# A change to a kernel

A Trainium2 kernel in raw Bass. Each change is traced through the code before it is run; then its result is given, and at the end why.

## The inputs

From the reference program:

~~~python
kernel_name = 'mk_macaron_d2_jaxref_r8_6e0142'
~~~

The reference program's inputs, by name, type and shape:

~~~text
L0_attn_x: float32 [8, 256, 128]
L0_attn_ln_gamma: float32 [128]
L0_attn_ln_beta: float32 [128]
L0_attn_w_qkv: float32 [128, 3072]
L0_attn_w_out: float32 [1024, 128]
L0_attn_b_out: float32 [128]
L0_ffn_ew: float32 [6, 3]
L0_ffn_act_w: float32 [6]
L0_ffn_We: float32 [20, 128, 128]
L0_ffn_be: float32 [20, 128]
L0_ffn_Wq: float32 [6, 128, 128]
L0_ffn_Wk: float32 [6, 128, 128]
L0_ffn_Wv: float32 [6, 128, 128]
L0_ffn_Wo: float32 [6, 128, 128]
L0_ffn_ln_g: float32 [128]
L0_ffn_ln_b: float32 [128]
L1_attn_in_proj_w: float32 [512, 128]
L1_attn_conv1d_w: float32 [256, 1, 4]
L1_attn_conv1d_bias: float32 [256]
L1_attn_x_proj_w: float32 [96, 256]
L1_attn_dt_proj_w: float32 [256, 64]
L1_attn_dt_proj_b: float32 [256]
L1_attn_A_log: float32 [256, 16]
L1_attn_D: float32 [256]
L1_attn_conv1db_w: float32 [256, 1, 4]
L1_attn_conv1db_bias: float32 [256]
L1_attn_x_projb_w: float32 [96, 256]
L1_attn_dt_projb_w: float32 [256, 64]
L1_attn_dt_projb_b: float32 [256]
L1_attn_A_b_log: float32 [256, 16]
L1_attn_D_b: float32 [256]
L1_attn_out_proj_w: float32 [128, 256]
L1_attn_fft_conv_w: float32 [512, 512, 5]
L1_attn_fft_conv_b: float32 [512]
L1_ffn_gate_w: float32 [128, 8]
L1_ffn_w1: float32 [8, 128, 64]
L1_ffn_w2: float32 [8, 64, 128]
L1_ffn_w3: float32 [8, 128, 64]
~~~

## The kernel

This version passes the check below. Parts that the changes do not touch are left out, as marked.

~~~python
from contextlib import ExitStack
import numpy as np
import concourse.bass as bass
from concourse import mybir
F32 = mybir.dt.float32
ALU = mybir.AluOpType
ACT = mybir.ActivationFunctionType
AX = mybir.AxisListType
P = 128
D = 128
B, N = 8, 256
TOK = B * N
TT = TOK // P
NODES = 6
HEADS, DH = 8, 16
# ... lines 16 to 26 left out
class Kernel:
    def __init__(self, nc, d, ctx):
        self.nc, self.d, self.ctx, self.sems = nc, d, ctx, {}
        self.x = self.sb("x", [P, TT, D])
        self.xT = self.sb("xT", [P, TOK])
        self.ident = self.sb("ident", [P, P])
        self.eps = self.sb("eps", [P, 1])
        self.eps6 = self.sb("eps6", [P, 1])
# ... lines 35 to 38 left out
    def sb(self, name, shape, ctx=None, dt=F32):
        return (ctx or self.ctx).enter_context(self.nc.sbuf_tensor(f"sb_{name}", shape, dt))
    def psum(self, name, shape, ctx, dt=F32):
# ... lines 42 to 45 left out
    def sem(self, name, ctx):
        if id(ctx) not in self.sems:
            self.sems[id(ctx)] = []
            ctx.callback(self.clear, id(ctx))
        self.sems[id(ctx)].append(self.nc.alloc_semaphore(name=name))
        return self.sems[id(ctx)][-1]
class Front:
    def __init__(self, k, tag, ctx, banks, y, twice=False, affine=None):
# ... lines 54 to 56 left out
        self.sd_sb = k.sem(f"{tag}_n_sd_sb", ctx)
        self.rs_sb = k.sem(f"{tag}_n_rs_sb", ctx)
        self.y_sb = k.sem(f"{tag}_n_y_sb", ctx)
        self.tp_ps = k.sem(f"{tag}_n_tp_ps", ctx)
        self.xT_sb = k.sem(f"{tag}_n_xT_sb", ctx)
    def root(self):
        k = self.k
        k.nc.scalar.activation(k.sd[:, :], k.mv[:, :, 1], ACT.Sqrt, scale=self.scale, bias=self.eps[:, :]).then_inc(self.sd_sb, 1)
    def invert(self, dve):
        k = self.k
        dve.wait_ge(self.sd_sb, 1)
        k.nc.vector.reciprocal(k.rs[:, :], k.sd[:, :]).then_inc(self.rs_sb, 1)
        dve.wait_ge(self.rs_sb, 1)
# ... lines 70 to 83 left out
    def evacuate(self, act, pair):
# ... lines 85 to 90 left out
        else:
            k.nc.scalar.activation(dst, self.banks[pair], ACT.Copy).then_inc(self.xT_sb, 1)
BF16 = mybir.dt.bfloat16
RUNS = (3, 2, 1)
ROWS = sum(RUNS) * DH
MAXROWS = 3 * HEADS
class FfnWeights:
    def __init__(self, k, ctx):
        self.wq = k.sb("ffn_wq", [P, NODES, D], ctx)
        self.wk = k.sb("ffn_wk", [P, NODES, D], ctx)
        self.wv = k.sb("ffn_wv", [P, NODES, D], ctx)
        self.we = k.sb("ffn_we", [P, NODES, D], ctx)
        self.wo = k.sb("ffn_wo", [P, NODES, D], ctx)
        self.bq = k.sb("ffn_bq", [P, NODES], ctx)
        self.bk = k.sb("ffn_bk", [P, NODES], ctx)
# ... lines 106 to 129 stand in the diff
        kept = k.sem("prep_kept", ctx)
        bv_sb = k.sem("prep_bv_sb", ctx)
# ... lines 132 to 165 stand in the diff
            nc.vector.memset(k.eps[:, :], LN_EPS)
            nc.vector.memset(k.eps6[:, :], FFN_EPS)
            nc.vector.memset(k.eps2[:, :], LN_EPS * LN_EPS)
            dve.wait_ge(x_loaded, 16)
            for t in range(TT):
                nc.vector.bn_stats(stats[:, t, :], k.x[:, t, :]).then_inc(stats_sb, 1)
# ... lines 172 to 188 stand in the diff
            nc.vector.tensor_tensor(w.bq[:, :], pb[:, :, 0], ewq[:, :], ALU.mult)
            nc.vector.tensor_tensor(w.bk[:, :], pb[:, :, 1], ew[:, 1, :], ALU.mult)
            nc.vector.tensor_tensor(beq[:, :], be[:, 0, :], ew[:, 0, :], ALU.mult).then_inc(chain, 1)
            dve.wait_ge(bvo_ps, 1)
            nc.vector.tensor_tensor(bvo[:, :], ps[:, 7, 0:NODES], aw[:, :], ALU.mult).then_inc(chain, 1)
            dve.wait_ge(chain, 2)
            nc.vector.tensor_tensor(w.bo[:, :], bvo[:, :], beq[:, :], ALU.add)
ITEMS = NODES * B
SCORE_LAG, MAX_LAG, EXP_LAG, SUM_LAG, OUT_LAG = 2, 3, 4, 5, 6
TAIL_LAG = OUT_LAG + 1
STACKS = 5
class Item:
    def __init__(self, n):
        self.n = n
        self.c, self.b = divmod(n, B)
# ... lines 204 to 210 stand in the diff
        qf = k.sb(f"{tag}_qf", [P, 2, 2, N], ctx)
        parts = k.sb(f"{tag}_parts", [P, 2, 6, N], ctx, BF16)
        r1 = k.sb(f"{tag}_r1", [P, 2, N], ctx)
        stack = k.sb(f"{tag}_stack", [P, STACKS, 2, HEADS, N], ctx, BF16)
        scr = [nc.dram_tensor(f"{tag}_scr{i}", (6, P, N), BF16).ap() for i in range(2)]
        v = k.sb(f"{tag}_v", [P, 2, 2, HEADS, SLOT], ctx)
        mx = k.sb(f"{tag}_mx", [P, 2, 2, HEADS], ctx)
        nmx = k.sb(f"{tag}_nmx", [P, 2, HEADS], ctx)
        mr = k.sb(f"{tag}_mr", [P, 2, HEADS], ctx)
        mp = k.sb(f"{tag}_mp", [P, 2, 3, HEADS], ctx, BF16)
        mrow = k.sb(f"{tag}_mrow", [MAXROWS, 2, N], ctx, BF16)
# ... lines 222 to 229 left out
        mv6 = k.sb(f"{tag}_mv6", [P, B, 2, 2], ctx)
        sd6 = k.sb(f"{tag}_sd6", [P, B, 2], ctx)
# ... lines 232 to 236 left out
        act_bank = k.psum(f"{tag}_a", [P, 512], ctx)
        mix_bank = k.psum(f"{tag}_d", [P, 512], ctx)
        mrow_ps = act_bank[0:MAXROWS, N:N + N // 2].bitcast(BF16)
# ... lines 240 to 243 left out
        s = {n: k.sem(f"{tag}_{n}", ctx) for n in names}
        graph = ExitStack()
        block = graph.enter_context(nc.Block())
        steps = range(ITEMS + TAIL_LAG)
        front = Front(k, tag, ctx, [t_bank[i // 2][:, i % 2 * 2:i % 2 * 2 + 2, :].rearrange("p a n -> p (a n)") for i in range(B // 2)], ny)
        rooted = {3: range(0, 4), 5: range(4, 6), 6: range(6, 7), 7: range(7, 8)}
        added = {3: (0, 1), 4: (2, 3), 5: (4, 5), 6: (6,), 7: (7,)}
        def ending(step, lag):
            n = step - lag - (ITEMS - B)
            return n if 0 <= n < B else None
        def tokens(t, item):
            return t[:, item.b * N:(item.b + 1) * N]
        @block.sync
# ... lines 257 to 262 stand in the diff
                    sp.wait_ge(s["lo_sb"], f.n + 1)
                    if f.n >= 2:
                        sp.wait_ge(s["stack0"], 16 * len(RUNS) * (f.n - 1))
                        sp.wait_ge(s["stack1"], 16 * len(RUNS) * (f.n - 1))
                    sp.dma_start(out.rearrange("t p n -> p t n"), parts[:, f.two, :, :]).then_inc(s["scr_in"], 16)
                    sp.wait_ge(s["scr_in"], 16 * (f.n + 1))
                    for g in range(NG):
                        if f.n >= STACKS:
                            sp.wait_ge(s["st_ps"], 4 * (f.n - STACKS) + 2 * g + 2)
                        row = 0
                        for n in RUNS:
                            src = bass.AP(out.tensor, g * GROUP * N,
                                          [[HEADS * N, n * DH], [(6 - n) * P * N, 2], [N, GROUP], [1, N]])
                            sp.dma_start(stack[row:row + n * DH, f.n % STACKS, :, g * GROUP:(g + 1) * GROUP, :], src)\
                                .then_inc(s[f"stack{g}"], 16)
                            row += n * DH
        @block.tensor
        def _(pe):
            def scores(a, j):
                g, half, pair = j // 4, j // 2 % 2, j % 2
                if j % 4 == 0:
                    pe.wait_ge(s[f"stack{g}"], 16 * len(RUNS) * (a.n + 1))
                if a.n * 8 + j >= 2:
                    pe.wait_ge(s["mx_sb"], a.n * 8 + j - 1)
                if j == 1 and ending(a.n + SCORE_LAG, TAIL_LAG) is not None:
                    pe.wait_ge(s["ty_sb"], ending(a.n + SCORE_LAG, TAIL_LAG) + 1)
# ... lines 289 to 293 left out
            def scores_t(e, i):
                g, half = divmod(i, 2)
                if i == 0:
                    pe.wait_ge(s["m_in"], 16 * (e.n + 1))
# ... lines 298 to 303 left out
                for h in range(GROUP):
                    last = nc.tensor.matmul(t_bank[i % 2][:, h, :],
                                            stack[:, e.n % STACKS, 1, g * GROUP + h, half * P:(half + 1) * P],
                                            stack[:, e.n % STACKS, 0, g * GROUP + h, :], start=True, stop=True)
                last.then_inc(s["st_ps"], 1)
            def queries(f):
# ... lines 310 to 315 left out
                elif f.n:
                    pe.wait_ge(s["qf_sb"], f.n)
                src = node_sources(f.c)[0]
                for i, wt in enumerate((w.wq, w.wk)):
# ... lines 320 to 344 stand in the diff
                        last = nc.tensor.matmul(act_bank[:, half * P:(half + 1) * P],
                                                x[:, e.b * N + half * P:e.b * N + (half + 1) * P], w.wv[:, e.c, :],
                                                start=True, stop=True)
                    last.then_inc(s["v_ps"], 1)
            def context(u):
                e, m = (Item(x) if x < ITEMS else None for x in (u.n + 1, u.n + 2))
                pe.wait_ge(s["pt_sb"], u.n * 4 + 4)
                if e:
                    pe.wait_ge(s["v_sb"], e.n + 1)
                    if m:
                        pe.wait_ge(s["mrow_sb"], m.n + 1)
                elif u.n:
# ... lines 357 to 364 left out
                last.then_inc(s["ctx_ps"], 1)
            def context_tok(o):
                pe.wait_ge(s["cs_sb"], o.n + 1)
# ... lines 368 to 376 left out
            def context_back(o):
# ... lines 378 to 381 left out
                last.then_inc(s["cb_ps"], 1)
            def output(o):
# ... lines 384 to 389 left out
                nc.tensor.matmul(mix_bank[:, 0:N], w.wo[:, o.c, :], cf[:, :], start=False, stop=True).then_inc(s["out_ps"], 1)
            def tail(r):
                pe.wait_ge(s["node_sb"], ITEMS - B + r + 1)
                pe.wait_ge(s["mx_sb"], 8 * min(ITEMS, ITEMS - B + r + TAIL_LAG - SCORE_LAG))
# ... lines 394 to 401 left out
            for step in steps:
# ... lines 403 to 406 left out
                if ending(step, TAIL_LAG) is not None:
                    tail(ending(step, TAIL_LAG))
# ... lines 409 to 413 left out
                    scores(a, 0)
                if e:
                    scores_t(e, 0)
                if a:
# ... lines 418 to 425 stand in the diff
                    queries(f)
                if a:
                    scores(a, 2)
                if e:
# ... lines 430 to 448 left out
        def _(act):
            def exponent(e, i):
                g, half = divmod(i, 2)
                act.wait_ge(s["st_ps"], e.n * 4 + i + 1)
                if e.n >= 2 and i == 0:
                    act.wait_ge(s["ctx_ps"], e.n - 1)
                nc.scalar.activation(pt[:, e.two, g, half, :, :], t_bank[i % 2][:, :, :], ACT.Exp).then_inc(s["pt_sb"], 1)
            front.root()
            front.evacuate(act, 0)
            for step in steps:
                f, m, e = ffn_item(step, 0), ffn_item(step, MAX_LAG), ffn_item(step, EXP_LAG)
                u, o = ffn_item(step, SUM_LAG), ffn_item(step, OUT_LAG)
                if o:
                    act.wait_ge(s["ctx_ps"], o.n + 1)
                    if o.n:
                        act.wait_ge(s["ct_ps"], o.n)
                    nc.scalar.activation(cs[:, :, :].rearrange("p g n -> p (g n)"), act_bank[:, :], ACT.Copy)\
                        .then_inc(s["cs_sb"], 1)
                if u:
# ... lines 468 to 480 stand in the diff
                        act.wait_ge(s["out_ps"], o.n)
                    nc.scalar.activation(cf[:, :], act_bank[:, 0:N], ACT.Copy).then_inc(s["cf_sb"], 1)
                if f:
                    act.wait_ge(s["qk_ps"], f.n + 1)
                    if f.n >= 2:
                        act.wait_ge(s["r1_sb"], f.n - 1)
                    for i, bias in enumerate((w.bq, w.bk)):
# ... lines 488 to 493 stand in the diff
                        act.wait_ge(s["st_ps"], 4 * (m.n - STACKS) + 4)
                    else:
                        act.wait_ge(s["rows_set"], m.n + 1)
# ... lines 497 to 517 stand in the diff
                if step < 2:
                    for pair in range(1 + step, 2 + 2 * step):
                        front.evacuate(act, pair)
        @block.vector
        def _(dve):
            def row_max(a, j):
                g, half, pair = j // 4, j // 2 % 2, j % 2
                dve.wait_ge(s["s_ps"], a.n * 8 + j + 1)
                if a.n >= 2 and j == 0:
                    dve.wait_ge(s["nmx_sb"], a.n - 1)
                head = g * GROUP + pair * 2
                nc.vector.tensor_reduce(mx[:, a.two, half, head:head + 2], s_bank[j % 2][:, :, :], AX.X, ALU.max)\
                    .then_inc(s["mx_sb"], 1)
            def normalize(o):
                dve.wait_ge(s["ct_ps"], o.n + 1)
                ct = mix_bank[:, :].rearrange("p (g a h e) -> p g a h e", g=NG, a=2, h=GROUP)
                nc.vector.reciprocal(rsum[:, :, :, :], ct[:, :, :, :, SUMROW]).then_inc(s["rsum_sb"], 1)
                dve.wait_ge(s["rsum_sb"], o.n + 1)
                if o.n:
                    dve.wait_ge(s["cb_ps"], o.n)
                for half in range(2):
                    last = nc.vector.tensor_tensor(
                        cn[:, half, :, :, :], ct[:, :, half, :, 0:DH],
                        rsum[:, :, half, :].rearrange("p g (h o) -> p g h o", o=1).broadcast_to([P, NG, GROUP, DH]),
                        ALU.mult)
                last.then_inc(s["cn_sb"], 1)
            def center(r):
# ... lines 545 to 550 left out
                last.then_inc(s["mv6_sb"], 1)
                dve.wait_ge(s["mv6_sb"], r + 1)
# ... lines 553 to 557 left out
            def add(r):
                dve.wait_ge(s["sd6_sb"], r + 1)
                nc.vector.reciprocal(rs6[:, r, :], sd6[:, r, :]).then_inc(s["rs6_sb"], 1)
# ... lines 561 to 563 left out
                for t in (2 * r, 2 * r + 1):
                    nc.vector.scalar_tensor_tensor(k.x[:, t, :], ty[:, r, t % 2, :], rs6[:, r, t % 2:t % 2 + 1], k.x[:, t, :],
                                                   ALU.mult, ALU.add).then_inc(s["x_sb"], 1)
                for t in (2 * r, 2 * r + 1):
                    dve.wait_ge(s["x_sb"], t + 1)
                    nc.vector.bn_stats(stx[:, r % 2, t % 2, :], k.x[:, t, :]).then_inc(s["stx_sb"], 1)
                for t in (2 * r, 2 * r + 1):
# ... lines 571 to 585 stand in the diff
                if ending(step, TAIL_LAG) is not None:
                    center(ending(step, TAIL_LAG))
                if o:
                    normalize(o)
                for j in range(8):
                    if a:
                        row_max(a, j)
                    if o and j == 4:
# ... lines 594 to 601 stand in the diff
        def _(pool):
            def negate(m):
                pool.wait_ge(s["mx_sb"], m.n * 8 + 8)
                if m.n:
                    pool.wait_ge(s["mp_sb"], m.n)
                nc.gpsimd.tensor_scalar(nmx[:, :, :], mx[:, m.two, :, :], -1.0, None, ALU.mult).then_inc(s["nmx_sb"], 1)
                pool.wait_ge(s["nmx_sb"], m.n + 1)
                if m.n:
                    pool.wait_ge(s["m_ps"], m.n)
                nc.gpsimd.tensor_copy(mp[:, :, 0, :], nmx[:, :, :]).then_inc(s["m1_sb"], 1)
                pool.wait_ge(s["m1_sb"], m.n + 1)
                nc.gpsimd.tensor_tensor(mr[:, :, :], nmx[:, :, :], mp[:, :, 0, :], ALU.subtract).then_inc(s["mr_sb"], 1)
                pool.wait_ge(s["mr_sb"], m.n + 1)
                nc.gpsimd.tensor_copy(mp[:, :, 1, :], mr[:, :, :]).then_inc(s["m2_sb"], 1)
                pool.wait_ge(s["m2_sb"], m.n + 1)
                nc.gpsimd.tensor_tensor(mp[:, :, 2, :], mr[:, :, :], mp[:, :, 1, :], ALU.subtract).then_inc(s["mp_sb"], 1)
            def split(f):
# ... lines 619 to 621 left out
                nc.gpsimd.tensor_copy(parts[:, f.two, 0:6:5, :], qf[:, f.two, :, :]).then_inc(s["hi_sb"], 1)
# ... lines 623 to 628 left out
                nc.gpsimd.tensor_copy(parts[:, f.two, 1:5:3, :], r1[:, :, :]).then_inc(s["mid_sb"], 1)
# ... lines 630 to 632 left out
            nc.gpsimd.memset(v[:, :, :, :, SUMROW:SLOT], 0.0).then_inc(s["v_zero"], 1)
            pool.wait_ge(s["v_zero"], 1)
            nc.gpsimd.memset(v[:, :, :, :, SUMROW:SUMROW + 1], 1.0).then_inc(s["v_zero"], 1)
            for step in steps:
# ... lines 637 to 641 left out
                if step == ITEMS - B:
                    pool.wait_ge(s["gb_in"], 16)
                    nc.gpsimd.tensor_scalar(gb[:, :, :], gb[:, :, :], 0.5, None, ALU.mult).then_inc(s["gb_sb"], 1)
                    pool.wait_ge(s["gb_sb"], 1)
                if ITEMS - B <= step < ITEMS:
                    xs = k.x[:, 2 * (step - ITEMS + B):2 * (step - ITEMS + B) + 2, :]
                    nc.gpsimd.tensor_tensor(xs, xs, gb[:, 1:2, :].broadcast_to([P, 2, D]), ALU.add).then_inc(s["xb_sb"], 1)
        graph.close()
HA, DA = 16, 64
QUADS = HA // 4
HALF = DA // 2
UNITS_A = B * QUADS
SOFT_LAG, TURN_LAG, PROJ_LAG = 2, 3, 4
# ... lines 655 to 659 left out
        self.two = n % 2
def attn_unit(step, lag):
    return Unit(step - lag) if 0 <= step - lag < UNITS_A else None
class AttnWeights:
    def __init__(self, k, ctx):
        self.wqk = k.sb("at_wqk", [P, 4, QUADS, P], ctx)
        self.wv = k.sb("at_wv", [P, HA * DA], ctx)
        self.wo = k.sb("at_wo", [P, HA // 2, D], ctx)
        self.rope = k.sb("at_rope", [P, 2, N], ctx)
        self.bo = k.sb("at_bo", [P, D], ctx)
        self.gb = k.sb("at_gb", [P, 2], ctx)
        self.loads = [(self.wqk, "wqk"), (self.wv, "wv1"), (self.wo, "wout"), (self.rope, "rope"), (self.gb, "at_gb")]
        self.loaded = k.sem("at_loaded", ctx)
def attn_phase(k, a):
    nc, d = k.nc, k.d
    wqk, wv, wo, rope, bo = a.wqk, a.wv, a.wo, a.rope, a.bo
    with ExitStack() as ctx:
# ... lines 677 to 679 left out
        mx = k.sb("at_mx", [P, 2, 8], ctx)
# ... lines 681 to 688 left out
        sc = [k.psum(f"at_sc{h}", [P, 2, N], ctx) for h in range(4)]
# ... lines 690 to 694 left out
        s = {n: k.sem(f"at_{n}", ctx) for n in names}
# ... lines 696 to 701 left out
        def _(pe):
# ... lines 703 to 711 left out
            def values(f, o):
                if o:
                    pe.wait_ge(s["x_sb"], o.n + 1)
                elif f.n:
                    pe.wait_ge(s["v_sb"], f.n)
# ... lines 717 to 719 left out
                last.then_inc(s["v_ps"], 1)
            def scores(m):
# ... lines 722 to 726 left out
                for qh in range(2):
                    for half in range(2):
                        for h in range(4):
                            rows = slice(h * HALF, (h + 1) * HALF)
# ... lines 731 to 743 left out
            def context(t):
# ... lines 745 to 747 left out
                if f:
                    pe.wait_ge(s["v_sb"], f.n + 1)
# ... lines 750 to 767 left out
            pe.wait_ge(a.loaded, 16 * (len(a.loads) + 1))
# ... lines 769 to 792 left out
        def _(dve):
            def rotate(f, which):
                dve.wait_ge(s["proj_ps"], 2 * f.n + which + 1)
                if f.n:
                    dve.wait_ge(s["rot_sb"], 4 * f.n - 2 + 2 * which)
                for i in range(2):
# ... lines 799 to 812 stand in the diff
                dve.wait_ge(s["pr_sb"], 4 * m.n + 2 * pair + 2)
                nc.vector.reciprocal(rinv[:, m.two, 4 * pair:4 * pair + 4], rsum[:, m.two, 4 * pair:4 * pair + 4])\
                    .then_inc(s["rinv_sb"], 1)
            def normalize(m):
                dve.wait_ge(s["rinv_sb"], 2 * m.n + 1)
                for i in range(4):
                    last = nc.vector.tensor_scalar(pr[:, m.two, i, :], pr[:, m.two, i, :], rinv[:, m.two, i:i + 1],
                                                   None, ALU.mult)
                last.then_inc(s["pn01_sb"], 1)
            def add(o):
# ... lines 823 to 825 left out
                else:
                    dve.wait_ge(s["bias"], 1)
# ... lines 828 to 830 left out
            def moments(b):
                dve.wait_ge(s["x_sb"], QUADS * (b + 1))
                for i in range(2):
                    nc.vector.bn_stats(stx[:, b % 2, i, :], k.x[:, 2 * b + i, :]).then_inc(s["stx_sb"], 1)
                for i in range(2):
                    dve.wait_ge(s["stx_sb"], 2 * b + i + 1)
                    nc.vector.bn_aggr(k.mv[:, 2 * b + i, :], stx[:, b % 2, i, :])
            front.invert(dve)
            for b in range(2):
                front.center(dve, b)
            dve.wait_ge(a.loaded, 16 * (len(a.loads) + 1))
            for step in steps:
# ... lines 843 to 869 stand in the diff
                pool.wait_ge(s["rope_sb"], 2 * f.n + which + 1)
                if f.n >= 2:
                    pool.wait_ge(s["sc_ps"], f.n - 1)
                nc.gpsimd.tensor_tensor(rot[:, f.two, which, 0, :], turned[:, which, 0, 0, :], turned[:, which, 1, 1, :],
                                        ALU.subtract).then_inc(s["rot_sb"], 1)
                nc.gpsimd.tensor_tensor(rot[:, f.two, which, 1, :], turned[:, which, 0, 1, :], turned[:, which, 1, 0, :],
                                        ALU.add).then_inc(s["rot_sb"], 1)
            def normalize(m):
                pool.wait_ge(s["rinv_sb"], 2 * m.n + 2)
                for i in range(4, 8):
                    last = nc.gpsimd.tensor_scalar(pr[:, m.two, i, :], pr[:, m.two, i, :], rinv[:, m.two, i:i + 1],
                                                   None, ALU.mult)
                last.then_inc(s["pn23_sb"], 1)
            for step in steps:
# ... lines 884 to 890 left out
                if step == 0:
                    pool.wait_ge(front.y_sb, B)
                    nc.gpsimd.tensor_tensor(k.x[:, :, :], k.x[:, :, :],
                                            bo[:, :].rearrange("p (o d) -> p o d", o=1).broadcast_to([P, TT, D]), ALU.add)\
                        .then_inc(s["bias"], 1)
        @block.scalar
        def _(act):
            def evacuate(t, h):
# ... lines 899 to 901 left out
                nc.scalar.activation(pt[:, h, :, :], tp[h % 2][:, :, :], ACT.Copy).then_inc(s["pt_sb"], 1)
            def context(o):
# ... lines 904 to 906 left out
                nc.scalar.activation(cx[:, o.two, :, :], vc[:, :, :], ACT.Copy).then_inc(s["cx_sb"], 1)
            def exponent(m, h):
# ... lines 909 to 911 left out
                for i in (2 * h, 2 * h + 1):
                    last = nc.scalar.activation(pr[:, m.two, i, :], sc[h][:, i % 2, :], ACT.Exp, scale=scale,
                                                bias=nmx[:, m.two, i:i + 1], accum_out=rsum[:, m.two, i:i + 1])
                last.then_inc(s["pr_sb"], 1)
            act.wait_ge(a.loaded, 16 * (len(a.loads) + 1))
            front.root()
            front.evacuate(act, 0)
            for step in steps:
# ... lines 920 to 933 left out
                if f:
                    act.wait_ge(s["v_ps"], f.n + 1)
                    if f.n >= VBUFS:
                        act.wait_ge(s["cx_ps"], f.n - VBUFS + 1)
                    nc.scalar.activation(v[:, f.n % VBUFS, :, :, :],
                                         vc[:, :, :].rearrange("p a (h e) -> p a h e", h=4), ACT.Copy).then_inc(s["v_sb"], 1)
# ... lines 940 to 945 left out
def moe_phase(k, tag, following=None):
# ... lines 947 to 949 left out
    with ExitStack() as ctx:
# ... lines 951 to 955 left out
        mx = k.sb(f"{tag}_mx", [P, TT], ctx)
# ... lines 957 to 974 left out
        s = {n: k.sem(f"{tag}_{n}", ctx) for n in names}
        block = ctx.enter_context(nc.Block())
        loads = [(wg, "gate_w"), (w1, "w1"), (w3, "w3"), (w2, "w2")]
# ... lines 978 to 986 left out
        def _(sp):
            for t, n in loads:
                sp.dma_start(t[tuple([slice(None)] * len(t.shape))], d[n]).then_inc(s["loaded"], 16)
            if following:
                for t, n in following.loads:
                    sp.dma_start(t[tuple([slice(None)] * len(t.shape))], d[n]).then_inc(following.loaded, 16)
                sp.dma_start(following.wc[:, :, :, :], d["cvr"].partition_broadcast(P)).then_inc(following.loaded, 16)
        @block.tensor
        def _(pe):
            for b in range(B):
                front.turn(pe, b)
            pe.wait_ge(s["loaded"], 16 * len(loads))
# ... lines 999 to 1021 left out
            def two(pair):
# ... lines 1023 to 1038 left out
        def _(pool):
# ... lines 1040 to 1044 left out
            def multiply(t, p):
# ... lines 1046 to 1048 left out
                nc.gpsimd.tensor_tensor(h[:, p, :], u1[:, p, :], u3[:, p, :], ALU.mult).then_inc(s["h_sb"], 1)
            def two(pair):
# ... lines 1051 to 1063 left out
        def _(act):
# ... lines 1065 to 1069 left out
            def step(t, p):
# ... lines 1071 to 1073 left out
                nc.scalar.activation(hT[:, p, :, :], tp[p][:, :, :], ACT.Copy).then_inc(s["hT_sb"], 1)
            schedule(act, step)
        @block.vector
        def _(dve):
# ... lines 1078 to 1103 left out
            def finish(t, p):
# ... lines 1105 to 1107 left out
                nc.vector.scalar_tensor_tensor(xs, yv, 0.5, xs, ALU.mult, ALU.add).then_inc(s["x_sb"], 1)
# ... lines 1109 to 1122 left out
            def two(pair):
# ... lines 1124 to 1181 left out
        self.loads = [(self.win, "win"), (self.cvb, "cvb"), (self.xpw, "xpw"), (self.dtw, "dtw"), (self.dtb, "dtb"),
                      (self.an, "alog"), (self.dp, "dp"), (self.wop, "wop"), (self.pick, "pick"), (self.fa, "fa"),
                      (self.gm, "gm"), (self.gi, "gi"), (self.cw, "cw"), (self.cb, "cb")]
        self.loaded = k.sem("mb_loaded", ctx)
def mamba_phase(k, w):
# ... lines 1187 to 1189 left out
    with ExitStack() as ctx:
# ... lines 1191 to 1416 left out
        def _(act):
            def front(f, slot):
# ... lines 1419 to 1425 left out
                elif slot in (2, 4):
# ... lines 1427 to 1430 left out
                    nc.scalar.activation(bcf[:, :], w_bank[:, 0, :], ACT.Copy).then_inc(s["bcf_sb"], 1)
                    nc.scalar.activation(dts[:, :], w_bank[:, 1, :], ACT.Copy).then_inc(s["dts_sb"], 1)
# ... lines 1433 to 1442 left out
            def softplus(f):
# ... lines 1444 to 1449 left out
                nc.scalar.activation(e[:, :, :, :], e[:, :, :, :], ACT.Ln, bias=1.0).then_inc(s["ln_sb"], 1)
# ... lines 1451 to 1462 left out
            def frequency(m, slot):
                seen = m.b * FREQ
                if slot == 0:
                    for c in range(DC):
                        act.wait_ge(s["f_ps"], seen + 2 + c)
                        nc.scalar.activation(yk[:, c, :], f_bank[(1 + c) % 2][:, :], ACT.Copy).then_inc(s["f_sb"], 1)
# ... lines 1469 to 1494 left out
            def step(f, m, o):
# ... lines 1496 to 1498 left out
                if o:
                    act.wait_ge(s["sq2_sb"], o.b + 1)
                    nc.scalar.activation(vv[:, :, :], vv[:, :, :], ACT.Sqrt).then_inc(s["v_sb"], 1)
                for slot in range(UNITS):
# ... lines 1503 to 1512 left out
                    if o and slot == 0:
                        act.wait_ge(s["zo_sb"], o.b + 1)
                        act.wait_ge(s["v_sb"], o.b + 1)
# ... lines 1516 to 1518 left out
                    if o and slot == 2:
                        act.wait_ge(s["mv_sb"], DC * (o.b + 1))
                        nc.scalar.activation(sd[:, :], mv[:, :, 1], ACT.Sqrt, bias=k.eps[:, :]).then_inc(s["sd_sb"], 1)
                    if o and slot == 3:
                        act.wait_ge(s["nm_sb"], o.b + 1)
                        for c in range(DC):
                            last = nc.scalar.activation(vv[:, c, :], vv[:, c, :], ACT.Identity, scale=rs[:, c:c + 1],
                                                        bias=nm[:, c:c + 1])
# ... lines 1527 to 1538 left out
            act.wait_ge(w.loaded, LOADS)
# ... lines 1540 to 1544 left out
        def _(dve):
# ... lines 1546 to 1572 left out
            def scan(m, un):
# ... lines 1574 to 1585 left out
                for c in range(DC):
                    flat = hb[:, c, :, :].rearrange("p i n -> p (i n)")
                    dve.wait_ge(s["dbu_sb"], DC * (n - 1) + c + 1)
                    nc.vector.tensor_tensor_scan(flat, da[:, un % 2, c, :, :].rearrange("p i n -> p (i n)"), flat, 0.0,
                                                 ALU.mult, ALU.add).then_inc(s["scan_sb"], 1)
                dve.wait_ge(s["c_ps"], n)
                for c in range(DC):
                    dve.wait_ge(s["scan_sb"], DC * (n - 1) + c + 1)
                    nc.vector.tensor_tensor(hb[:, c, :, :], hb[:, c, :, :], c_bank[:, :, :], ALU.mult).then_inc(s["hc_sb"], 1)
# ... lines 1595 to 1603 left out
            def energy(o):
                dve.wait_ge(s["f_sb"], FREQ * (o.b + 1))
                nc.vector.scalar_tensor_tensor(vv[:, :, :], sq[:, :, 0:N], 1.0, sq[:, :, N:2 * N], ALU.mult, ALU.add).then_inc(s["sq2_sb"], 1)
            def strengths(o):
                n = o.b + 1
                nc.vector.tensor_reduce(zm[:, :], sz[:, o.parity, :, :], AX.X, ALU.max).then_inc(s["zmax"], 1)
                dve.wait_ge(s["zmax"], n)
                since(dve, "vz_sb", n - 1)
                nc.vector.scalar_tensor_tensor(zo[:, :], zm[:, :], -1.0, zm[:, :], ALU.mult, ALU.max).then_inc(s["zo_sb"], 1)
# ... lines 1613 to 1627 left out
            def moments(o):
                n = o.b + 1
                yf = ys[:, o.parity, :, :]
                dve.wait_ge(s["st_sb"], DC * n)
                for c in range(DC):
                    nc.vector.bn_aggr(mv[:, c, :], st[:, c, :]).then_inc(s["mv_sb"], 1)
            def combine(o):
# ... lines 1635 to 1640 left out
                nc.vector.scalar_tensor_tensor(nm[:, :], mv[:, :, 0], -1.0, rs[:, :], ALU.mult, ALU.mult).then_inc(s["nm_sb"], 1)
# ... lines 1642 to 1689 left out
            dve.wait_ge(w.loaded, LOADS)
# ... lines 1691 to 1699 left out
            nc.vector.tensor_scalar(an[:, :, :, :], an[:, :, :, :], -1.0, None, ALU.mult).then_inc(s["consts"], 1)
# ... lines 1701 to 1728 left out
def store_phase(k):
    nc = k.nc
    with ExitStack() as ctx:
        stored = k.sem("stored", ctx)
        block = ctx.enter_context(nc.Block())
        @block.sync
        def _(sp):
            sp.dma_start(k.d["out"], k.x[:, :, :]).then_inc(stored, 16)
            sp.wait_ge(stored, 16)
def program(nc, d):
    with ExitStack() as ctx:
        k = Kernel(nc, d, ctx)
        with ExitStack() as ffn_ctx:
# ... lines 1742 to 1749 stand in the diff
            mw = MambaWeights(k, mamba_ctx)
            moe_phase(k, "m3", mw)
            mamba_phase(k, mw)
        moe_phase(k, "m5")
        store_phase(k)
def layout(i):
    f = np.float32
    a = {n: np.asarray(v) for n, v in i.items()}
    x = a["L0_attn_x"].reshape(TT, P, D).transpose(1, 0, 2)
    edges = np.array([node_sources(c)[1] for c in range(NODES)])
    we = a["L0_ffn_We"][edges]
    def by_dim(w):
        return w.reshape(NODES, D, HEADS, DH).transpose(1, 0, 3, 2).reshape(D, NODES, D)
# ... lines 1763 to 1768 left out
    rows = lambda m: m.reshape(-1, P, m.shape[1]).transpose(1, 0, 2)
# ... lines 1770 to 1772 left out
    def both(forward, backward):
        v = np.stack([m[forward], m[backward]])
        return v.reshape(2, DC, P, *v.shape[2:]).transpose(2, 0, 1, *range(3, v.ndim + 1))
    xpw = np.zeros((P, 2, DC, 2, P), f)
    for r, n in enumerate(("x_proj_w", "x_projb_w")):
        wt = m[n].T.reshape(DC, P, DT_RANK + 2 * STATE).transpose(1, 0, 2)
        for i in range(3):
            xpw[:, r, :, 0, i * 2 * STATE:(i + 1) * 2 * STATE] = wt[:, :, DT_RANK:]
        xpw[:, r, :, 1, :DT_RANK] = wt[:, :, :DT_RANK]
    dtw = np.zeros((P, 2, CH_I), f)
    dtw[:DT_RANK] = np.stack([m["dt_proj_w"].T, m["dt_projb_w"].T], 1)
    w13 = {n: a[f"L1_ffn_{n}"].transpose(1, 0, 2).reshape(D, EXPERTS * HID) for n in ("w1", "w3")}
# ... lines 1785 to 1799 stand in the diff
        "wv1": wqkv[:, 2].reshape(D, HA * DA),
        "wout": a["L0_attn_w_out"].reshape(HA // 2, P, D).transpose(1, 0, 2),
        "b_out": a["L0_attn_b_out"],
        "rope": rope,
        "win": a["L1_attn_in_proj_w"].T,
        "cvr": np.stack([m["conv1d_w"][:, 0].T, m["conv1db_w"][:, 0].T]),
# ... lines 1806 to 1836 left out
~~~

## The check

Each version is built for the chip and then run in the instruction-level simulator with its race detector on. The run must end, and the outputs must be finite and agree with the reference within bounds. A version can fail by a data race, a semaphore race, a deadlock, NaN or inf, wrong values, a read of memory that it has not written, or a refusal by the build. The simulator fills memory that was never written with NaN and refuses most reads of bytes that still belong to an earlier tile. The race detector takes semaphore waits and drains, with what follows from them, as order. Queue order serves between TensorE's matmuls and transposes, except in the row-tile case below; on another engine it does not order a compute instruction's write after an earlier compute instruction's read, whatever the distance. It also counts as data races, when nothing orders them, two engines on one PSUM bank and 32-partition quadrant, reads included; two matmuls from different row tiles of one tiling mode into one bank and quadrant; and two Pool instructions in which different Q7 cores both read or both write the same 16 partitions, the cores being counted from each operand's start partition. A wait on an engine's compute instruction covers its earlier compute instructions. Most reads of SBUF or PSUM bytes last written under another tensor's name are refused, padding included.

## Change 1, to the kernel above

~~~diff
--- before.py
+++ after.py
@@ -106,24 +106,20 @@
         self.bo = k.sb("ffn_bo", [P, NODES], ctx)
         self.identb = k.sb("ffn_identb", [P, P], ctx, BF16)
         self.hot = k.sb("ffn_hot", [P, HEADS], ctx)
-def ffn_prepare(k, w, a):
+def ffn_prepare(k, w):
     nc, d = k.nc, k.d
     with ExitStack() as ctx:
-        weT = k.sb("prep_weT", [P, 3, NODES, D], ctx)
-        wq = k.sb("prep_wq", [P, NODES, D], ctx)
-        wk = k.sb("prep_wk", [P, NODES, D], ctx)
-        wv = k.sb("prep_wv", [P, NODES, D], ctx)
-        wo = k.sb("prep_wo", [P, NODES, D], ctx)
-        we = k.sb("prep_we", [P, NODES, D], ctx)
-        be = k.sb("prep_be", [P, 3, NODES], ctx)
-        ew = k.sb("prep_ew", [P, 3, NODES], ctx)
-        aw = k.sb("prep_aw", [P, NODES], ctx)
+        wn = k.sb("prep_wn", [P, NODES, 8, D], ctx)
+        vec = k.sb("prep_vec", [P, 7 * NODES], ctx)
+        be = vec[:, 0:3 * NODES].rearrange("p (a c) -> p a c", a=3)
+        ew = vec[:, 3 * NODES:6 * NODES].rearrange("p (a c) -> p a c", a=3)
+        aw = vec[:, 6 * NODES:7 * NODES]
         ewq = k.sb("prep_ewq", [P, NODES], ctx)
         bv = k.sb("prep_bv", [P, NODES], ctx)
         bvo = k.sb("prep_bvo", [P, NODES], ctx)
         beq = k.sb("prep_beq", [P, NODES], ctx)
         ps = k.psum("prep_ps", [P, 8, 512], ctx)
-        loaded = k.sem("prep_loaded", ctx)
+        loaded = [k.sem(f"prep_loaded{c}", ctx) for c in range(NODES)]
         scaled = k.sem("prep_scaled", ctx)
         products = k.sem("prep_products", ctx)
         biases = k.sem("prep_biases", ctx)
@@ -132,34 +128,34 @@
         bvo_ps = k.sem("prep_bvo_ps", ctx)
         chain = k.sem("prep_chain", ctx)
         x_loaded = k.sem("prep_x_loaded", ctx)
+        vec_loaded = k.sem("prep_vec_loaded", ctx)
         stats_sb = k.sem("prep_stats_sb", ctx)
         stats = k.sb("prep_stats", [P, TT, 6], ctx)
         block = ctx.enter_context(nc.Block())
-        loads = [(weT, "weT"), (wq, "wq"), (wk, "wk"), (wv, "wv"), (wo, "wo"), (we, "weq"),
-                 (be, "be"), (ew, "ew"), (aw, "aw"), (w.hot, "hot")]
         @block.sync
         def _(sp):
-            sp.dma_start(k.x[:, :, :], d["x"]).then_inc(x_loaded, 16)
-            for t, n in loads:
-                sp.dma_start(t[tuple([slice(None)] * len(t.shape))], d[n]).then_inc(loaded, 16)
-            sp.dma_start(k.ident[:, :], d["ident"]).then_inc(loaded, 16)
-            for t, n in a.loads:
-                sp.dma_start(t[tuple([slice(None)] * len(t.shape))], d[n]).then_inc(a.loaded, 16)
-            sp.dma_start(a.bo[:, :], d["b_out"].partition_broadcast(P)).then_inc(a.loaded, 16)
+            for c in range(NODES):
+                sp.dma_start(wn[:, c, :, :], d["wn"][:, c, :, :]).then_inc(loaded[c], 16)
+                if c == 0:
+                    sp.dma_start(k.x[:, :, :], d["x"]).then_inc(x_loaded, 16)
+                    sp.dma_start(vec[:, :], d["vec"]).then_inc(vec_loaded, 16)
+                    sp.dma_start(k.ident[:, :], d["ident"]).then_inc(vec_loaded, 16)
+                    sp.dma_start(w.hot[:, :], d["hot"]).then_inc(vec_loaded, 16)
         @block.tensor
         def _(pe):
-            pe.wait_ge(loaded, 16 * (len(loads) + 1))
             for c in range(NODES):
-                for i, t in enumerate((wq, wk, wv)):
-                    last = nc.tensor.matmul(ps[:, c, i * D:(i + 1) * D], weT[:, i, c, :], t[:, c, :], start=True, stop=True)
+                pe.wait_ge(loaded[c], 16)
+                for i in range(3):
+                    last = nc.tensor.matmul(ps[:, c, i * D:(i + 1) * D], wn[:, c, i, :], wn[:, c, 3 + i, :], start=True, stop=True)
                 last.then_inc(products, 1)
-            for c in range(NODES):
-                for i, t in enumerate((wq, wk, wv)):
-                    last = nc.tensor.matmul(ps[:, 6, 4 * c + i:4 * c + i + 1], t[:, c, :], be[:, i, c:c + 1], start=True, stop=True)
+                if c == 0:
+                    pe.wait_ge(vec_loaded, 48)
+                for i in range(3):
+                    last = nc.tensor.matmul(ps[:, 6, 4 * c + i:4 * c + i + 1], wn[:, c, 3 + i, :], be[:, i, c:c + 1], start=True, stop=True)
             last.then_inc(biases, 1)
             pe.wait_ge(bv_sb, 1)
             for c in range(NODES):
-                last = nc.tensor.matmul(ps[:, 7, c:c + 1], wo[:, c, :], bv[:, c:c + 1], start=True, stop=True)
+                last = nc.tensor.matmul(ps[:, 7, c:c + 1], wn[:, c, 6, :], bv[:, c:c + 1], start=True, stop=True)
             last.then_inc(bvo_ps, 1)
         @block.vector
         def _(dve):
@@ -172,17 +168,18 @@
             for t in range(TT):
                 dve.wait_ge(stats_sb, t + 1)
                 nc.vector.bn_aggr(k.mv[:, t, :], stats[:, t, :])
-            dve.wait_ge(loaded, 16 * (len(loads) + 1))
+            dve.wait_ge(vec_loaded, 48)
             nc.vector.tensor_scalar(ewq[:, :], ew[:, 0, :], float(DH) ** -0.5, None, ALU.mult).then_inc(scaled, 1)
             nc.vector.tensor_copy(w.identb[:, :], k.ident[:, :])
             dve.wait_ge(scaled, 1)
             for c in range(NODES):
+                dve.wait_ge(loaded[c], 16)
                 dve.wait_ge(products, c + 1)
                 nc.vector.tensor_scalar(w.wq[:, c, :], ps[:, c, 0:D], ewq[:, c:c + 1], None, ALU.mult)
                 nc.vector.tensor_scalar(w.wk[:, c, :], ps[:, c, D:2 * D], ew[:, 1, c:c + 1], None, ALU.mult)
                 nc.vector.tensor_scalar(w.wv[:, c, :], ps[:, c, 2 * D:3 * D], ew[:, 2, c:c + 1], None, ALU.mult)
-                nc.vector.tensor_scalar(w.we[:, c, :], we[:, c, :], ew[:, 0, c:c + 1], None, ALU.mult)
-                nc.vector.tensor_scalar(w.wo[:, c, :], wo[:, c, :], aw[:, c:c + 1], None, ALU.mult)
+                nc.vector.tensor_scalar(w.we[:, c, :], wn[:, c, 7, :], ew[:, 0, c:c + 1], None, ALU.mult)
+                nc.vector.tensor_scalar(w.wo[:, c, :], wn[:, c, 6, :], aw[:, c:c + 1], None, ALU.mult)
             dve.wait_ge(biases, 1)
             pb = ps[:, 6, 0:4 * NODES].rearrange("p (c e) -> p c e", e=4)
             nc.vector.tensor_tensor(bv[:, :], pb[:, :, 2], ew[:, 2, :], ALU.mult).then_inc(bv_sb, 1)
@@ -204,7 +201,7 @@
         self.two = n % 2
 def ffn_item(step, lag):
     return Item(step - lag) if 0 <= step - lag < ITEMS else None
-def ffn_phase(k, w, tag):
+def ffn_phase(k, w, tag, following=None):
     nc, d = k.nc, k.d
     with ExitStack() as ctx:
         nodes = [k.xT] + [k.sb(f"{tag}_node{c}", [P, TOK], ctx) for c in range(NODES)]
@@ -257,6 +254,10 @@
         def _(sp):
             sp.dma_start(gb[:, :, :], d["ln_gb"].partition_broadcast(P)).then_inc(s["gb_in"], 16)
             for step in steps:
+                if following and step == ITEMS + 1:
+                    for t, n in following.loads:
+                        sp.dma_start(t[tuple([slice(None)] * len(t.shape))], d[n]).then_inc(following.loaded, 16)
+                    sp.dma_start(following.bo[:, :], d["b_out"].partition_broadcast(P)).then_inc(following.loaded, 16)
                 f = ffn_item(step, 1)
                 if f:
                     out = scr[f.two]
@@ -320,25 +321,19 @@
                     last = nc.tensor.matmul(mix_bank[:, i * N:(i + 1) * N], wt[:, f.c, :], tokens(nodes[src[i]], f),
                                             start=True, stop=True)
                 last.then_inc(s["qk_ps"], 1)
-            def max_rows(m, e, o):
-                if e and not o:
-                    pe.wait_ge(s["v_sb"], e.n)
-                elif m.n:
-                    pe.wait_ge(s["mrow_sb"], m.n)
-                if o:
-                    pe.wait_ge(s["cs_sb"], o.n + 1)
-                pe.wait_ge(s["mp_sb"], m.n + 1)
-                for half in range(2):
-                    last = nc.tensor.transpose(mrow_ps[:, half * P:(half + 1) * P],
-                                               mp[:, half, :, :].rearrange("p t h -> p (t h)"), w.identb[:, :])
-                last.then_inc(s["m_ps"], 1)
             def values(m, e, o):
                 if o:
                     pe.wait_ge(s["cf_sb"], o.n + 1)
                 elif e:
                     pe.wait_ge(s["v_sb"], e.n)
+                    if m:
+                        pe.wait_ge(s["mrow_sb"], m.n)
                 if m:
-                    pe.wait_ge(s["mrow_sb"], m.n + 1)
+                    pe.wait_ge(s["mp_sb"], m.n + 1)
+                    for half in range(2):
+                        last = nc.tensor.transpose(mrow_ps[:, half * P:(half + 1) * P],
+                                                   mp[:, half, :, :].rearrange("p t h -> p (t h)"), w.identb[:, :])
+                    last.then_inc(s["m_ps"], 1)
                 if e:
                     x = nodes[node_sources(e.c)[0][2]]
                     for half in range(2):
@@ -418,8 +413,6 @@
                     scores(a, 1)
                 if e:
                     scores_t(e, 1)
-                if m:
-                    max_rows(m, e, o)
                 if o:
                     context_back(o)
                 if f and step >= EXP_LAG:
@@ -468,13 +461,6 @@
                     exponent(u, 3)
                 if e:
                     exponent(e, 0)
-                if m:
-                    act.wait_ge(s["m_ps"], m.n + 1)
-                    if o:
-                        act.wait_ge(s["cb_ps"], o.n + 1)
-                    if m.n >= 2:
-                        act.wait_ge(s["m_in"], 16 * (m.n - 1))
-                    nc.scalar.activation(mrow[:, m.two, :], mrow_ps, ACT.Copy).then_inc(s["mrow_sb"], 1)
                 if o:
                     act.wait_ge(s["cb_ps"], o.n + 1)
                     if o.n:
@@ -488,6 +474,28 @@
                         last = nc.scalar.activation(qf[:, f.two, i, :], mix_bank[:, i * N:(i + 1) * N], ACT.Identity,
                                                     bias=bias[:, f.c:f.c + 1])
                     last.then_inc(s["qf_sb"], 1)
+                r = ending(step, TAIL_LAG)
+                if r in rooted:
+                    n = len(rooted[r])
+                    act.wait_ge(s["mv6_sb"], r + 1)
+                    nc.scalar.activation(sd6[:, r + 1 - n:r + 1, :], mv6[:, r + 1 - n:r + 1, :, 1], ACT.Sqrt, bias=k.eps6[:, :])\
+                        .then_inc(s["sd6_sb"], n)
+                if m:
+                    act.wait_ge(s["m_ps"], m.n + 1)
+                    if e:
+                        act.wait_ge(s["v_ps"], e.n + 1)
+                    if m.n >= 2:
+                        act.wait_ge(s["m_in"], 16 * (m.n - 1))
+                    nc.scalar.activation(mrow[:, m.two, :], mrow_ps, ACT.Copy).then_inc(s["mrow_sb"], 1)
+                if e:
+                    act.wait_ge(s["v_ps"], e.n + 1)
+                    if e.n >= 2:
+                        act.wait_ge(s["ctx_ps"], e.n - 1)
+                    else:
+                        act.wait_ge(s["v_zero"], 2)
+                    nc.scalar.activation(v[:, e.two, :, :, 0:DH],
+                                         act_bank[:, 0:N].rearrange("p (a h e) -> p a h e", a=2, h=HEADS),
+                                         ACT.Copy).then_inc(s["v_sb"], 1)
                 if m:
                     act.wait_ge(s["mrow_sb"], m.n + 1)
                     if m.n >= STACKS:
@@ -497,21 +505,6 @@
                     nc.scalar.dma_start(stack[ROWS:ROWS + MAXROWS, m.n % STACKS, 0, :, :],
                                         mrow[:, m.two, :].rearrange("p (o n) -> p o n", o=1).broadcast_to([MAXROWS, HEADS, N]))\
                         .then_inc(s["m_in"], 16)
-                r = ending(step, TAIL_LAG)
-                if r in rooted:
-                    n = len(rooted[r])
-                    act.wait_ge(s["mv6_sb"], r + 1)
-                    nc.scalar.activation(sd6[:, r + 1 - n:r + 1, :], mv6[:, r + 1 - n:r + 1, :, 1], ACT.Sqrt, bias=k.eps6[:, :])\
-                        .then_inc(s["sd6_sb"], n)
-                if e:
-                    act.wait_ge(s["v_ps"], e.n + 1)
-                    if e.n >= 2:
-                        act.wait_ge(s["ctx_ps"], e.n - 1)
-                    else:
-                        act.wait_ge(s["v_zero"], 2)
-                    nc.scalar.activation(v[:, e.two, :, :, 0:DH],
-                                         act_bank[:, 0:N].rearrange("p (a h e) -> p a h e", a=2, h=HEADS),
-                                         ACT.Copy).then_inc(s["v_sb"], 1)
                 if e:
                     exponent(e, 1)
                     exponent(e, 2)
@@ -571,15 +564,14 @@
                     dve.wait_ge(s["stx_sb"], t + 1)
                     nc.vector.bn_aggr(k.mv[:, t, :], stx[:, r % 2, t % 2, :])
             def rows(p):
-                nc.vector.memset(stack[ROWS:P, p, :, :, :], 0.0).then_inc(s["rows_set"], 1)
-                dve.wait_ge(s["rows_set"], p + 1)
+                nc.vector.memset(stack[ROWS:P, p, 0, :, :], 0.0).then_inc(s["rows_set"], 1)
                 nc.vector.tensor_copy(stack[ROWS:P, p, 1, :, :],
                                       w.hot[ROWS:P, :].rearrange("p (h o) -> p h o", o=1).broadcast_to([P - ROWS, HEADS, N]))\
                     .then_inc(s["hot_set"], 1)
             front.invert(dve)
             for b in range(B):
                 front.center(dve, b)
-            for p in range(3):
+            for p in range(2):
                 rows(p)
             for step in steps:
                 a, o = ffn_item(step, SCORE_LAG), ffn_item(step, OUT_LAG)
@@ -594,8 +586,8 @@
                         dve.wait_ge(s["out_ps"], o.n + 1)
                         nc.vector.tensor_scalar(tokens(nodes[o.c + 1], o), mix_bank[:, 0:N], w.bo[:, o.c:o.c + 1], None,
                                                 ALU.add).then_inc(s["node_sb"], 1)
-                if a and a.n + 3 < STACKS:
-                    rows(a.n + 3)
+                if a and a.n + 2 < STACKS:
+                    rows(a.n + 2)
                 for r in added.get(ending(step, TAIL_LAG), ()):
                     add(r)
         @block.gpsimd
@@ -799,14 +791,12 @@
                     last = nc.vector.tensor_tensor(turned[:, which, i, :, :], proj[:, :, :],
                                                    rope[:, i:i + 1, :].broadcast_to([P, 2, N]), ALU.mult)
                 last.then_inc(s["rope_sb"], 1)
-            def row_max(m, pair):
-                if pair == 0:
+            def row_max(m, h):
+                if h == 0:
                     dve.wait_ge(s["sc_ps"], m.n + 1)
-                for h in (2 * pair, 2 * pair + 1):
-                    last = nc.vector.tensor_reduce(mx[:, m.two, 2 * h:2 * h + 2], sc[h][:, :, :], AX.X, ALU.max)
-                last.then_inc(s["mx_sb"], 1)
+                nc.vector.tensor_reduce(mx[:, m.two, 2 * h:2 * h + 2], sc[h][:, :, :], AX.X, ALU.max).then_inc(s["mx_sb"], 1)
             def negate(m, pair):
-                dve.wait_ge(s["mx_sb"], 2 * m.n + pair + 1)
+                dve.wait_ge(s["mx_sb"], 4 * m.n + 2 * pair + 2)
                 nc.vector.tensor_scalar(nmx[:, m.two, 4 * pair:4 * pair + 4], mx[:, m.two, 4 * pair:4 * pair + 4], -scale,
                                         None, ALU.mult).then_inc(s["nmx_sb"], 1)
             def invert(m, pair):
@@ -843,27 +833,27 @@
                 f, m, o = attn_unit(step, 0), attn_unit(step, SOFT_LAG), attn_unit(step, PROJ_LAG)
                 if m:
                     row_max(m, 0)
+                    row_max(m, 1)
                     negate(m, 0)
-                    row_max(m, 1)
+                    row_max(m, 2)
                 if o:
                     add(o)
-                z = attn_unit(step, PROJ_LAG + 1)
-                if z and z.p == QUADS - 1:
-                    moments(z.b)
-                if m:
-                    negate(m, 1)
                 if f:
                     rotate(f, 0)
                 if m:
+                    row_max(m, 3)
+                    negate(m, 1)
                     invert(m, 0)
+                    normalize(m)
+                    invert(m, 1)
                 if f:
                     rotate(f, 1)
                 if step == 0:
                     for b in range(2, B):
                         front.center(dve, b)
-                if m:
-                    invert(m, 1)
-                    normalize(m)
+                z = attn_unit(step, PROJ_LAG + 1)
+                if z and z.p == QUADS - 1:
+                    moments(z.b)
         @block.gpsimd
         def _(pool):
             def rotate(f, which):
@@ -1742,8 +1732,8 @@
             w = FfnWeights(k, ffn_ctx)
             with ExitStack() as attn_ctx:
                 a = AttnWeights(k, attn_ctx)
-                ffn_prepare(k, w, a)
-                ffn_phase(k, w, "f0")
+                ffn_prepare(k, w)
+                ffn_phase(k, w, "f0", a)
                 attn_phase(k, a)
             ffn_phase(k, w, "f2")
         with ExitStack() as mamba_ctx:
@@ -1785,15 +1775,11 @@
     return {
         "x": x,
         "ident": np.eye(P, dtype=f),
-        "weT": we.transpose(3, 1, 0, 2),
-        "weq": we[:, 0].transpose(1, 0, 2),
-        "wq": by_dim(a["L0_ffn_Wq"]),
-        "wk": by_dim(a["L0_ffn_Wk"]),
-        "wv": a["L0_ffn_Wv"].transpose(1, 0, 2),
-        "wo": a["L0_ffn_Wo"].transpose(1, 0, 2),
-        "be": a["L0_ffn_be"][edges].transpose(2, 1, 0),
-        "ew": np.broadcast_to(a["L0_ffn_ew"].T, (P, 3, NODES)),
-        "aw": np.broadcast_to(a["L0_ffn_act_w"], (P, NODES)),
+        "wn": np.concatenate([we.transpose(3, 0, 1, 2),
+                              np.stack([by_dim(a["L0_ffn_Wq"]), by_dim(a["L0_ffn_Wk"]), a["L0_ffn_Wv"].transpose(1, 0, 2),
+                                        a["L0_ffn_Wo"].transpose(1, 0, 2), we[:, 0].transpose(1, 0, 2)], 2)], 2),
+        "vec": np.concatenate([a["L0_ffn_be"][edges].transpose(2, 1, 0), np.broadcast_to(a["L0_ffn_ew"].T, (P, 3, NODES)),
+                               np.broadcast_to(a["L0_ffn_act_w"], (P, 1, NODES))], 1).reshape(P, 7 * NODES),
         "hot": ((slot >= ROWS) & (slot < ROWS + MAXROWS) & ((slot - ROWS) % HEADS == np.arange(HEADS))).astype(f),
         "at_gb": np.stack([a["L0_attn_ln_gamma"], a["L0_attn_ln_beta"]], 1),
         "wqk": wqkv[:, :2].transpose(0, 1, 4, 2, 3, 5).reshape(D, 4, QUADS, P),
~~~

### Trace

1. Hunks, in order.
- `ffn_prepare`: eight weight tiles become `wn`, and be/ew/aw become views of `vec`. `loaded` becomes six semaphores, `vec_loaded` is new, and the attention loads leave. PE, DVE and sync loops change.
- `ffn_phase`: `following` loads are issued on sync at `step == ITEMS + 1`.
- PE: `max_rows` is folded into `values`; the call is removed. Bank `act_bank`, semaphores `m_ps`, `mrow_sb`, `v_sb`.
- ACT: the mrow copy moves behind cf, qf and sd6; v follows it; the mrow DMA moves behind v.
- DVE `rows`: memset of plane 0 only, self-wait dropped, two initial calls, then `a.n + 2`.
- Attention DVE: `row_max` per h, `mx_sb` four per unit, order changed, `moments` last.
- `program` and `layout` follow.

2. Are the packed arrays the same data? `we.transpose(3,0,1,2)` is (D, 6, 3, D). The stack of five [D, 6, D] arrays on axis 2 is (D, 6, 5, D), and the concatenation is (D, 6, 8, D). Index 0-2 is the old `weT[:, i, c, :]`, 3/4/5 are q/k/v, 6 is wo, 7 is we. PE uses `wn[:, c, i, :]` against `wn[:, c, 3 + i, :]`; DVE uses 7 for we and 6 for wo. All match. `vec` is 18 + 18 + 6 = 42 columns, and the views cut at 18 and 36. Bytes per partition: `wn` is 24576, equal to 9216 + 5*3072; `vec` is 168, equal to 72 + 72 + 24.

3. Does each prep read wait for its load? `loaded[c]` receives one DMA of 16; PE and DVE both wait for 16. `vec_loaded` receives vec, ident and hot, so 48 is the full total and no partial count is used. x has its own `x_loaded`. PE at c=0 waits for 48 before the first `be` read. No gap appears.

4. Can PE and DVE meet in a prep bank? PE writes bank c, then four-column groups in bank 6. DVE reads bank c after `products` c+1, and PE never returns to bank c. Bank 6 is read only after `biases`, which sits after the c loop on the last bias matmul. Bank 7 is written after `bv_sb`. Each matmul has start and stop, so bit clearing in bank 6 harms no sum.

5. Late attention loads: steps run 0..54 and 49 is included. The last `f` at lag 1 is step 48, so the loads follow all scratch traffic. The number of increments is still len + 1, matching `a.loaded, 16 * (len(a.loads) + 1)` on PE, DVE and ACT. Pool reads `bo` after `front.y_sb` reaches B; DVE issues centers 2..7 only after its own `a.loaded` wait, so that read is ordered. The tiles are allocated before the prep, so nothing else occupies them. The f2 call leaves `following` None.

6. `act_bank` by step. Step 3: m=0, e and o absent. PE waits `mp_sb` 1, transposes into columns 256:384, `m_ps`=1; ACT copies, `mrow_sb`=1. Step 4: m=1, e=0: PE waits `v_sb` 0 and `mrow_sb` 1, transposes, then writes 0:256. ACT waits `m_ps` 2 and `v_ps` 1 before reading mrow, so PE is out of the bank. Step 5: m=2, e=1, u=0: waits `v_sb` 1 and `mrow_sb` 2; afterwards context(0) waits `v_sb` 2 and `mrow_sb` 3. Step 6: o=0: PE waits `cf_sb` 1. ACT's earlier mrow and v reads stand before cf on its queue, and a wait on cf covers them. Step 30 repeats this with o=24, e=26, m=27.

7. End: step 51 has m absent, e=47, o=45: no transpose, v only, and context(46) waits `v_sb` 48. Step 52 has neither. The call site of `values` is left out, but the old body already guarded `if e:` and `if m:` separately, which fits a call with e absent at step 3.

8. What went away with `max_rows`? Its `cs_sb` wait kept PE off the bank while ACT copied cs. The transposes now stand behind cf, which follows cs on ACT. A bf16 transpose clears the bank's bits, as the Trainium skill's PSUM page says; the value matmuls come after with start=True, so nothing is lost. The mrow read is 24 partitions, written in full by both halves.

9. Deadlock in the FFN? ACT order is cf, qf, sd6, mrow, v. cf needs context_back, which no longer stands behind `m_ps` on PE. qf needs queries, before `values` or earlier. sd6 needs `mv6_sb` from center, first in the DVE step. `mp_sb` needs Pool's negate on the previous step's maxima. PE reaches `values` after cf, with no dependence on mrow of the same step. No cycle shows.

10. `rows`: the memset writes plane 0 and the copy plane 1, disjoint, so the dropped wait protected an overlap that is gone. All 32 partitions of plane 1 come from `w.hot[ROWS:P, :]`. Slot p=2 is set at step 2 (a.n=0), slot 4 at step 4; the mrow DMA for p comes at step p+3 and waits `rows_set` p+1. Rows 120-127 of plane 0 stay zero. The waiter of `hot_set` is left out.

11. Attention counts: per unit four `mx_sb`; negate waits 4n+2 and 4n+4, after row_max 1 and 3 respectively. `normalize` waits `rinv_sb` 2n+1, met by invert(m,0), whose `pr_sb` 4n+2 covers i=0..3. ACT may read sc[0] while DVE reads sc[2] or sc[3]: each [P,2,N] fp32 tile is 2 KiB, its own bank. Other waits on `mx_sb`, if any, are not printed.

12. Does the new order cycle? negate(m,1) now stands after rotate(f,0), which waits `proj_ps` 2f+1. If PE placed scores, waiting on exponents of m, before that projection, it would lock; the PE loop is left out, so this stays open. invert(m,1) before rotate(f,1) needs only ACT exponents. Nothing printed shows ACT needing rotate(f,1) first.

13. `moments` at the step's end reads batch z.b, whose adds finished a step earlier; it waits `x_sb`. Reuse of `stx[b % 2]` two batches later follows an `x_sb` wait on adds issued after the old bn_aggr.

14. Weighing: no fault is established. The riskiest new access is the transpose into `act_bank` beside ACT's reads, closed by `pe.wait_ge(s["cf_sb"], o.n + 1)` and the `v_ps` wait before mrow. The residual risk is the unprinted PE order in attention. The forecast is a pass.

Verdict before the run: it passes the check (chance of passing: 77 in 100).

### Result

The version passed the check.

## Why change 1 passed

A near version failed with a semaphore race:

~~~text
SemaphoreRace: PE (I-65) waits for semaphore $101 prep_loaded >= 16, which can be met by SP (I-52) (incremented it to 16) and also by SP (I-60) (incremented it to 80): on hardware the wait may pass after either.
~~~

From that version to this one:

~~~diff
--- before.py
+++ after.py
@@ -120,5 +120,5 @@
         beq = k.sb("prep_beq", [P, NODES], ctx)
         ps = k.psum("prep_ps", [P, 8, 512], ctx)
-        loaded = k.sem("prep_loaded", ctx)
+        loaded = [k.sem(f"prep_loaded{c}", ctx) for c in range(NODES)]
         scaled = k.sem("prep_scaled", ctx)
         products = k.sem("prep_products", ctx)
@@ -136,5 +136,5 @@
         def _(sp):
             for c in range(NODES):
-                sp.dma_start(wn[:, c, :, :], d["wn"][:, c, :, :]).then_inc(loaded, 16)
+                sp.dma_start(wn[:, c, :, :], d["wn"][:, c, :, :]).then_inc(loaded[c], 16)
                 if c == 0:
                     sp.dma_start(k.x[:, :, :], d["x"]).then_inc(x_loaded, 16)
@@ -145,5 +145,5 @@
         def _(pe):
             for c in range(NODES):
-                pe.wait_ge(loaded, 16 * (c + 1))
+                pe.wait_ge(loaded[c], 16)
                 for i in range(3):
                     last = nc.tensor.matmul(ps[:, c, i * D:(i + 1) * D], wn[:, c, i, :], wn[:, c, 3 + i, :], start=True, stop=True)
@@ -174,4 +174,5 @@
             dve.wait_ge(scaled, 1)
             for c in range(NODES):
+                dve.wait_ge(loaded[c], 16)
                 dve.wait_ge(products, c + 1)
                 nc.vector.tensor_scalar(w.wq[:, c, :], ps[:, c, 0:D], ewq[:, c:c + 1], None, ALU.mult)
@@ -254,5 +255,5 @@
             sp.dma_start(gb[:, :, :], d["ln_gb"].partition_broadcast(P)).then_inc(s["gb_in"], 16)
             for step in steps:
-                if following and step == ITEMS // 2:
+                if following and step == ITEMS + 1:
                     for t, n in following.loads:
                         sp.dma_start(t[tuple([slice(None)] * len(t.shape))], d[n]).then_inc(following.loaded, 16)
~~~

The easiest place to break is the start of the prep, where PE now begins on node 0 while the other node loads are still in flight.

The near version counted all six `wn` DMAs on one `loaded` and waited for `16 * (c + 1)`. Its message names the first of those waits, `prep_loaded >= 16`, as one that SP I-52 or SP I-60 can meet. By the printed loop I-60, which brought the count to 80, is the fifth `wn` load.

The deciding rule is in the message, and the Trainium skill's DMA page agrees: engines finish independently, completion is not FIFO per issuing engine, and a semaphore shared by DMAs in flight can reach a count before the first has fully landed. That page reports stale reads on trn2 from this pattern. This kernel on a chip is not run.

Here `then_inc(loaded[c], 16)` with `pe.wait_ge(loaded[c], 16)` gives each semaphore one DMA, and 16 is its full total. `vec_loaded` carries three DMAs but is waited on only at 48, its total. The kernel before the change shared `loaded` among eleven DMAs safely, because PE and DVE both waited for `16 * (len(loads) + 1)`, the full 176.

The trace in hindsight. Step 1 miscounts: six weight tiles, not eight, become `wn`, since `weT` alone held three of its eight slices; nothing later rests on that count. Step 3 decided it: it recounted three DMAs for the 48 of `vec_loaded` and one DMA of 16 per `loaded[c]`, and the latter is exactly the property the near version lacked. Step 14 named the `act_bank` transposes as the riskiest access instead; their waits in steps 6 to 8 recount correctly.

Step 12 left the attention order open because the PE loop is left out, step 9 guessed the place of `queries` ("before `values` or earlier"), and step 10 left the waiter of `hot_set` open. The pass settles these for the simulator only.

To carry over. When one wait for all loads is split into a wait per piece, check that every increment a wait does not count is ordered after that wait or after the increments it counts; a running count over DMAs in flight together on one queue does not say which has landed.
